# A change to a kernel

A Trainium2 kernel in raw Bass. Each change is traced through the code before it is run; then its result is given, and at the end why.

## The inputs

From the reference program:

~~~python
kernel_name = 'mk_macaron_d2_jaxref_r8_bc59e0'
~~~

The reference program's inputs, by name, type and shape:

~~~text
L0_attn_x: float32 [8, 256, 128]
L0_attn_w_in: float32 [8, 16, 16]
L0_attn_b_in: float32 [8, 16]
L0_attn_w_a: float32 [8, 16, 16]
L0_attn_b_a: float32 [8, 16]
L0_attn_a_param: float32 [128]
L0_ffn_Wr: float32 [8, 128]
L0_ffn_W1: float32 [8, 512, 128]
L0_ffn_b1: float32 [8, 512]
L0_ffn_W2: float32 [8, 128, 512]
L0_ffn_b2: float32 [8, 128]
L1_attn_Wqkv: float32 [128, 384]
L1_attn_bqkv: float32 [384]
L1_attn_Wproj: float32 [128, 128]
L1_attn_bproj: float32 [128]
L1_attn_w1: float32 [1, 32]
L1_attn_b1: float32 [32]
L1_attn_w2: float32 [32, 16]
L1_attn_b2: float32 [16]
L1_attn_c_param: float32 []
L1_attn_L_multiplier: float32 []
L1_ffn_Wqkv: float32 [6, 128, 3072]
L1_ffn_q_scale: float32 [6, 64]
L1_ffn_k_scale: float32 [6, 64]
L1_ffn_Wo: float32 [6, 1024, 128]
L1_ffn_ln_g: float32 [6, 128]
L1_ffn_ln_b: float32 [6, 128]
L1_ffn_W1: float32 [6, 128, 682]
L1_ffn_b1: float32 [6, 682]
L1_ffn_W2: float32 [6, 341, 128]
L1_ffn_b2: float32 [6, 128]
~~~

## The kernel

This version passes the check below. Parts that the changes do not touch are left out, as marked.

~~~python
import numpy as np
import concourse.bass as bass
from concourse import mybir
from contextlib import ExitStack
FP32 = mybir.dt.float32
BF16 = mybir.dt.bfloat16
FP32R = mybir.dt.float32r
ALU = mybir.AluOpType
ACT = mybir.ActivationFunctionType
AX = mybir.AxisListType
P = 128
B, T = 8, 256
# ... lines 13 to 21 left out
NH, HD, BW = 16, 8, 32
HV = HD + 2
INIT_L = 512.0
DEPTH, HEADS, DH, WIN = 6, 16, 64, 32
INNER = HEADS * DH
DI = int(P * 4 * 2 / 3)
HG = 4
GJ = HEADS // HG
UP = 2 * GJ
NP = B // 2
UL = NP * UP
# ... lines 33 to 120 left out
def moe_phase(nc, res, d, M, XN):
    bank, ident = res["bank"], res["ident"]
    with ExitStack() as ctx:
# ... lines 124 to 151 left out
        up, act_d, down, weighed, added = sem("moe_up"), sem("moe_act"), sem("moe_down"), sem("moe_weighed"), sem("moe_added")
# ... lines 153 to 156 left out
        with nc.Block() as block:
# ... lines 158 to 176 left out
            def _(act):
                act.wait_ge(dch, 2)
                nc.scalar.activation(pr[:, :, :], lg[:, :, :], ACT.Exp).then_inc(lgd, 1)
                for q in range(TILES // 4):
                    act.wait_ge(combT_d, q + 1)
                    nc.scalar.activation(combT[:, q * CH:(q + 1) * CH], bank[1 + q][0:EXPERTS, :],
                                         ACT.Copy).then_inc(combT_e, 1)
            @block.vector
            def _(dve):
# ... lines 186 to 190 left out
                L = bank[0][:, 0:TE].rearrange("p (t e) -> p t e", e=EXPERTS)
# ... lines 192 to 220 left out
        with nc.Block() as block:
# ... lines 222 to 236 left out
            def _(pe):
# ... lines 238 to 245 left out
                def out(e, par, c, first):
# ... lines 247 to 252 left out
                    i.then_inc(down, 1)
                def pair(k, first):
                    for par in range(2):
                        for c in range(NC):
                            hidden(k * 2 + par, par, c, first)
                            if c:
                                out(k * 2 + par, par, c - 1, first)
                            elif par or not first:
                                e_before = k * 2 + (par - 1)
                                out(e_before, 1 - par, NC - 1, False)
                pair(0, True)
                with pe.Fori(1, EXPERTS // 2) as k:
                    pair(k, False)
                out(EXPERTS - 1, 1, NC - 1, False)
            @block.scalar
            def _(act):
                def gelus(e, par, c, first):
                    if not (first and c < 2 and par == 0):
                        act.wait_ge(down, idx(e, c) - 1)
                    if c == 0:
                        act.wait_ge(w_ld[par], (e - par) * 24 + 48)
                    for f in range(FB):
                        act.wait_ge(up, idx(e, c) * FB + (f + 1))
                        nc.scalar.activation(H[:, c % 2, f * CH:(f + 1) * CH], bank[f][:, :], ACT.Gelu,
                                             bias=bb[:, par, f:f + 1]).then_inc(act_d, 1)
                def pair(k, first):
                    for par in range(2):
                        for c in range(NC):
                            gelus(k * 2 + par, par, c, first)
                pair(0, True)
                with act.Fori(1, EXPERTS // 2) as k:
                    pair(k, False)
            @block.vector
            def _(dve):
                def weigh(k, par, c, first):
                    e = k * 2 + par
                    if c == 0:
                        dve.wait_ge(cb_ld[par], k * 16 + 16)
                        dve.wait_ge(w_ld[par], k * 48 + 48)
                    dve.wait_ge(down, idx(e, c) + 1)
                    if not (first and par == 0 and c < 2):
                        dve.wait_ge(added, idx(e, c) - 1)
                    nc.vector.scalar_tensor_tensor(out=tmp[:, c % 2, :], in0=bank[4 + c % 2][:, :],
                                                   scalar=bb[:, par, FB:FB + 1], in1=cbc[:, par, c * CH:(c + 1) * CH],
                                                   op0=ALU.add, op1=ALU.mult).then_inc(weighed, 1)
                for par in range(2):
                    for c in range(NC):
                        weigh(0, par, c, True)
                with dve.Fori(1, EXPERTS // 2) as k:
                    for par in range(2):
                        for c in range(NC):
                            weigh(k, par, c, False)
# ... lines 305 to 430 left out
def local_transformer_phase(nc, res, d, X):
    bank, avg, eps, ident = res["bank"], res["avg"], res["eps"], res["ident"]
    A, TB, V_, PT_, F_, W_ = bank[0:2], bank[2], bank[2], bank[5], bank[6], bank[7]
# ... lines 434 to 437 left out
    with ExitStack() as ctx:
# ... lines 439 to 446 left out
        wraw = sb("lt_wraw", [P, GJ, GROUPCOLS])
# ... lines 448 to 463 left out
        vv = sb("lt_vv", [P, 2, 2, HG * DH])
# ... lines 465 to 476 left out
        wrld, wold = [[sem(f"lt_{n}{j}") for j in range(GJ)] for n in ("wrld", "wold")]
# ... lines 478 to 481 left out
        ptT, ptE, pvd, oTe, wod, xup = [sem("lt_" + n) for n in ("ptT", "ptE", "pvd", "oTe", "wod", "xup")]
        vp, vE, vst, xcd, xsd = [sem("lt_" + n) for n in ("vp", "vE", "vst", "xcd", "xsd")]
        vld = [sem(f"lt_vld{k}") for k in range(4)]
        fmean, fdev, fsq, fvar, flog, frs = [sem("lt_f" + n) for n in ("mean", "dev", "sq", "var", "log", "rs")]
        fn1, fn2, fhi, flo = [sem("lt_f" + n) for n in ("n1", "n2", "hi", "lo")]
        fg, fgd, fa, fhd, fy, fx = [sem("lt_f" + n) for n in ("g", "gd", "a", "hd", "y", "x")]
# ... lines 488 to 496 left out
            sp.dma_start(dst[:, :], src.rearrange("a p n -> (a p) n")).then_inc(s, 16)
        def high_group(act, layer, j):
            act.wait_ge(wrld[j], layer * 16 + 16)
            nc.scalar.activation(wh[:, j * GROUPCOLS:(j + 1) * GROUPCOLS], wraw[:, j, :], ACT.Copy).then_inc(whigh, 1)
        def low_group(pool, layer, j):
            c = slice(j * GROUPCOLS, (j + 1) * GROUPCOLS)
            pool.wait_ge(whigh, layer * GJ + (j + 1))
            nc.gpsimd.tensor_tensor(wl[:, c], wraw[:, j, :], wh[:, c].bitcast(FP32), ALU.subtract).then_inc(wlow, 1)
        def high_up(act, layer):
            act.wait_ge(w1ld, layer * 16 + 16)
            nc.scalar.activation(w1h[:, :], w1[:, :], ACT.Copy).then_inc(w1high, 1)
        def low_up(pool, layer):
            pool.wait_ge(w1high, layer + 1)
            nc.gpsimd.tensor_tensor(w1l[:, :], w1[:, :], w1h[:, :].bitcast(FP32), ALU.subtract).then_inc(w1low, 1)
        with nc.Block() as block:
            @block.sync
            def _(sp):
                for j in range(GJ):
                    load_group(sp, 0, j)
                qs = bass.AP(tensor=d["lt_qs"].tensor, offset=0, ap=[[0, P], [1, DEPTH * 4 * DH]])
                sp.dma_start(gl[:, :, :].rearrange("p k n -> p (k n)"), qs).then_inc(qsld, 16)
                sp.wait_ge(ipad, 1)
                sp.dma_start(d["v_scratch"][:, 0:WIN, :].rearrange("n p c -> p n c"),
                             vv[0:WIN, :, :, :].rearrange("p n t c -> p (n t) c")).then_inc(ist, 16)
                load_columns(sp, w1, "lt_w1", 0, 0, w1ld)
                for j in range(GJ):
# ... lines 523 to 528 left out
            def _(act):
                for j in range(GJ):
# ... lines 531 to 542 left out
            def _(pool):
                nc.gpsimd.memset(vv[0:WIN, :, :, :], 0.0).then_inc(ipad, 1)
                nc.gpsimd.memset(qkT[:, :, :, 0:WIN], 0.0)
                for j in range(GJ):
                    low_group(pool, 0, j)
                low_up(pool, 0)
        def unit(layer, s):
            while s < 0:
                layer, s = layer - 1, s + UL
            while s >= UL:
                layer, s = layer + 1, s - UL
            if isinstance(layer, int) and not 0 <= layer < DEPTH:
                return None
            return layer, s
        def back(u, k):
            return unit(u[0], u[1] - k)
        def ahead(u, k):
            return unit(u[0], u[1] + k) or (DEPTH - 1, UL - 1)
        def pair(layer, p):
            u = unit(layer, p * UP)
            return u and (u[0], u[1] // UP)
        def chunk(layer, s, after):
            return None if (s - after) % UP else pair(layer, (s - after) // UP)
        def next_layer(layer, s, after, j):
            u = unit(layer, s - after - j)
            return None if u is None or u[1] or (isinstance(layer, int) and layer == DEPTH) else u[0] + 1
        def upto(eng, s, u, n=1, per=1):
            if u is not None:
                eng.wait_ge(s, u[0] * (UL * per) + (u[1] * per + n))
        def upto_pair(eng, s, c, n=1, per=1):
            if c is not None:
                eng.wait_ge(s, c[0] * (NP * per) + (c[1] * per + n))
        def level(eng, u):
            if u is None or isinstance(u[0], int):
                return u and u[0] * UL + (u[1] + 1)
            return eng.compute_val(u[0] * UL + (u[1] + 1))
        def level_pair(eng, c):
            n = c[0] * (4 * NP) + (4 * c[1] + 4)
            return n if isinstance(n, int) else eng.compute_val(n)
        def stream(eng, slot, tail):
            for s in range(UL):
                slot(0, s)
            with eng.Fori(1, DEPTH) as layer:
                for s in range(UL):
                    slot(layer, s)
            for s in range(tail):
                slot(DEPTH, s)
        def batch(u):
            return u[1] // GJ
# ... lines 592 to 595 left out
        with nc.Block() as block:
            @block.sync
            def _(sp):
                def spread(u):
                    k = u[1] % 4
                    upto(sp, vE, u)
                    rows = d["v_scratch"][k, WIN:WIN + T, :]
                    sp.dma_start(rows.rearrange("(t p) c -> p t c", t=2), vv[:, u[1] % 2, :, :]).then_inc(vst, 16)
                    upto(sp, vst, u, 16, 16)
# ... lines 605 to 608 left out
                def reload(layer, s):
                    later = not (isinstance(layer, int) and layer == 0)
                    if s == 16:
                        for j in range(GJ):
                            sp.wait_ge(wlow, layer * GJ + (j + 1))
                            load_group(sp, layer + 1, j)
                    if later and 2 <= s < 2 + GJ:
                        upto(sp, wod, unit(layer, s - 2 - GJ))
# ... lines 617 to 620 left out
                    if later and s == 8:
                        sp.wait_ge(fn2, layer * NP)
                        load_columns(sp, fva, "lt_fv", layer, 0, fvald)
                    if later and s == 16:
                        sp.wait_ge(fx, layer * (4 * NP))
                        load_columns(sp, fvb, "lt_fv", layer, 2, fvbld)
                        sp.wait_ge(fy, layer * NP)
                        load_columns(sp, w2, "lt_w2", layer, 0, w2ld)
                def slot(L, s):
                    u1 = unit(L, s - 1)
                    if u1:
                        spread(u1)
                    if not isinstance(L, int) or L < DEPTH:
                        reload(L, s)
                stream(sp, slot, 1)
                for j in range(GJ):
                    sp.wait_ge(wrld[j], 16 * (DEPTH + 1))
            @block.tensor
            def _(pe):
                def project(u, t):
                    j, half = u[1] % GJ, batch(u) % 2
# ... lines 642 to 644 left out
                    if u[1] < GJ:
                        pe.wait_ge(wlow, u[0] * GJ + (j + 1))
                    upto(pe, sqd[t], back(u, 1))
                    upto(pe, rotd[t], back(u, 1), 2, 2)
                    c = slice(j * GROUPCOLS, j * GROUPCOLS + 512)
                    exact_product(nc, A[t][:, :], x, (wh[:, c], wl[:, c])).then_inc(qkp[t], 1)
                def turn(u, t):
                    upto(pe, qkd[t], u)
                    if t == 0:
                        upto(pe, vE, u)
                    else:
                        upto(pe, tE[0], u)
                    for q in range(4):
                        ins = nc.tensor.transpose(TB[:, q * P:(q + 1) * P], t1[:, u[1] % 2, t, q * P:(q + 1) * P], ident[:, :])
                    ins.then_inc(tT[t], 1)
                def values(u):
                    j, half = u[1] % GJ, batch(u) % 2
                    upto(pe, tE[1], back(u, 1))
                    c = slice(j * GROUPCOLS + 512, (j + 1) * GROUPCOLS)
                    for t in range(2):
                        ins = exact_product(nc, V_[:, t * HG * DH:(t + 1) * HG * DH],
                                            (xh[:, half, t, :], xl[:, half, t, :]), (wh[:, c], wl[:, c]))
                    ins.then_inc(vp, 1)
                def scores(u):
                    par = u[1] % 2
                    here, read, taken = level(pe, u), level(pe, back(u, 1)), level(pe, back(u, 3))
# ... lines 671 to 687 left out
                def turn_weights(u):
                    pe.wait_ge(vld[u[1] % 4], u[0] * (UL * 8) + (u[1] // 4 * 32 + 32))
                    if u[1] % UP == 5:
                        upto_pair(pe, fgd, pair(u[0], (u[1] - 13) // UP), 2, 3)
                    upto(pe, pnd, u)
                    upto(pe, ptE, back(u, 1))
                    for c in range(4):
                        ins = nc.tensor.transpose(PT_[:, c * P:(c + 1) * P],
                                                  pb[:, u[1] % 4, 2 * c:2 * c + 2, :].rearrange("p r k -> p (r k)"), ident[:, :])
                    ins.then_inc(ptT, 1)
                def weigh(u):
                    k = u[1] % 4
                    read, taken, turned = level(pe, ahead(u, 2)), level(pe, back(u, 1)), level(pe, u)
# ... lines 701 to 715 left out
                    ins.then_inc(pvd, 1)
                def merge(u):
                    j = u[1] % GJ
                    if u[1] < GJ:
                        pe.wait_ge(wold[j], u[0] * 16 + 16)
                    upto(pe, oTe, u)
                    if j == 0 and unit(u[0], u[1] - 1):
                        pe.wait_ge(xup, u[0] * (2 * B) + 2 * batch(u))
                    for r in range(2):
                        ins = nc.tensor.matmul(W_[:, 0:T], wo[:, (2 * j + r) * P:(2 * j + r + 1) * P], oT[:, u[1] % 2, r, :],
                                               start=(j == 0 and r == 0), stop=(j == GJ - 1 and r == 1), skip_group_check=True)
                    ins.then_inc(wod, 1)
                def mean(c):
                    upto_pair(pe, fhd, pair(c[0], c[1] - 1), 2, 3)
# ... lines 730 to 743 stand in the diff
                        upto_pair(pe, fgd, c, 1, 3)
                    if c[1] == 0:
                        pe.wait_ge(w1low, c[0] + 1)
                    into = PT_ if k == 1 else F_
                    exact_product(nc, into[0:n, :], (w1h[:, DI + o:DI + o + n], w1l[:, DI + o:DI + o + n]),
                                  (rh[:, :], rl[:, :])).then_inc(fg, 1)
                def linear(c, k):
                    o, n = DB[k]
                    if k == 0:
                        upto_pair(pe, fgd, c, 3, 3)
# ... lines 754 to 760 stand in the diff
                def down(c):
                    upto_pair(pe, fhd, c, 3, 3)
                    if c[1] == 0:
                        pe.wait_ge(w2ld, c[0] * 16 + 16)
                    upto_pair(pe, fhd, c, 3, 3)
                    for k, (o, n) in enumerate(DB):
                        ins = nc.tensor.matmul(F_[:, :], w2[0:n, k * P:(k + 1) * P], hh[0:n, k, :], start=(k == 0), stop=(k == 2))
# ... lines 768 to 818 stand in the diff
                def square_of(u, t):
                    upto(act, qkp[t], u)
                    upto(act, ssd[t], back(u, 1))
                    nc.scalar.activation(sq[:, t, :], A[t][:, :], ACT.Square).then_inc(sqd[t], 1)
                def take_turned(u, t):
                    upto(act, tT[t], u)
                    upto(act, simd, back(u, 2))
                    nc.scalar.activation(qkT[:, u[1] % 2, :, WIN + t * P:WIN + (t + 1) * P],
                                         TB.rearrange("p (a n) -> p a n", a=4), ACT.Copy).then_inc(tE[t], 1)
                def first_guess(u):
# ... lines 829 to 832 left out
                    upto(act, rnd, back(u, 2))
                    nc.scalar.activation(y0[:, par, :], y0[:, par, :], ACT.Exp, scale=-0.5,
                                         bias=res["ln1024"][:, 0:1]).then_inc(y0d, 1)
                def exponentials(u, e):
                    par = u[1] % 2
                    upto(act, mxd, u)
                    upto(act, rdd, back(u, 2))
                    for c in range(4 * e, 4 * e + 4):
                        p = pb[:, u[1] % 4, c, :]
                        ins = nc.scalar.activation(p, p, ACT.Exp, bias=mx[:, par, c:c + 1], accum_out=sm[:, par, c:c + 1])
                    ins.then_inc(expd, 1)
                def take_weights(u):
                    upto(act, ptT, u)
# ... lines 846 to 856 stand in the diff
                    nc.scalar.activation(oT[:, u[1] % 2, :, :], O2, ACT.Copy).then_inc(oTe, 1)
                def square_deviation(c):
                    upto_pair(act, fdev, c)
                    nc.scalar.activation(sqf[:, :], dev[:, :], ACT.Square).then_inc(fsq, 1)
                def inverse_deviation(c):
                    upto_pair(act, fvar, c)
                    nc.scalar.activation(sqf[:, :], F_[:, :], ACT.Ln, bias=eps[:, 0:1]).then_inc(flog, 1)
                    upto_pair(act, flog, c)
                    upto_pair(act, flo, pair(c[0], c[1] - 1))
                    nc.scalar.activation(rs[:, :], sqf[:, :], ACT.Exp, scale=-0.5).then_inc(frs, 1)
                def high(c):
                    upto_pair(act, fn2, c)
                    upto_pair(act, fa, pair(c[0], c[1] - 1), 3, 3)
                    nc.scalar.activation(rh[:, :], rs[:, :], ACT.Copy).then_inc(fhi, 1)
                def gelus(c):
                    if c[1] == 0:
                        act.wait_ge(fvbld, c[0] * 16 + 16)
                    for k, (o, n) in enumerate(DB):
                        upto_pair(act, fg, c, (1, 2, 3)[k], 3)
                        upto_pair(act, fhd, pair(c[0], c[1] - 1), k + 1, 3)
                        into = PT_ if k == 1 else F_
# ... lines 878 to 916 stand in the diff
                        high_group(act, next_layer(L, s, 30, 0), 0)
                    if next_layer(L, s, 30, 1) is not None:
                        high_group(act, next_layer(L, s, 30, 1), 1)
                    if next_layer(L, s, 30, 2) is not None:
                        high_group(act, next_layer(L, s, 30, 2), 2)
                    if next_layer(L, s, 30, 3) is not None:
                        high_group(act, next_layer(L, s, 30, 3), 3)
                nc.scalar.preload_act_table_set("natural_log_exp_and_others")
                stream(act, slot, 10)
            @block.vector
            def _(dve):
                def table(u, t, cs):
                    o = (2 * t + cs) * 2 * DH
                    if not isinstance(u[0], int):
                        return tab[:, bass.ds(u[0] * (8 * DH) + o, 2 * DH)]
                    return tab[:, u[0] * 8 * DH + o:u[0] * 8 * DH + o + 2 * DH]
                def sine(u, t):
                    upto(dve, sqd[t], u)
                    upto(dve, padd[t], back(u, 1))
                    a4 = A[t][:, :].rearrange("p (w h u c) -> p w h u c", w=2, u=2, c=DH // 2)
                    o4 = t2[:, t, :].rearrange("p (w h u c) -> p w h u c", w=2, u=2, c=DH // 2)
                    s4 = table(u, t, 1).rearrange("p (w u c) -> p w u c", w=2, u=2).unsqueeze(2).to_broadcast([P, 2, HG, 2, DH // 2])
                    nc.vector.tensor_tensor(o4, a4[:, :, :, ::-1, :], s4, ALU.mult).then_inc(rotd[t], 1)
                def cosine(u, t):
                    upto(dve, sqd[t], u)
                    upto(dve, tT[t], back(u, 2))
                    c3 = table(u, t, 0).rearrange("p (w c) -> p w c", w=2).unsqueeze(2).to_broadcast([P, 2, HG, DH])
                    nc.vector.tensor_tensor(t1[:, u[1] % 2, t, :].rearrange("p (w h c) -> p w h c", w=2, c=DH),
                                            A[t][:, :].rearrange("p (w h c) -> p w h c", w=2, c=DH), c3, ALU.mult).then_inc(rotd[t], 1)
                def lengths(u, t):
                    upto(dve, sqd[t], u)
                    nc.vector.tensor_reduce(ss[:, u[1] % 2, 8 * t:8 * t + 8], sq[:, t, :].rearrange("p (h c) -> p h c", c=DH),
                                            AX.X, ALU.add).then_inc(ssd[t], 1)
                def floor(u):
                    upto(dve, ssd[0], u)
                    upto(dve, ssd[1], u)
                    nc.vector.tensor_tensor(vm[:, u[1] % 2, :], ss[:, u[1] % 2, :], res["tiny"][:, :], ALU.max).then_inc(vmd, 1)
                def newton(u):
# ... lines 955 to 960 left out
                    upto(dve, qkd[0], back(u, 2))
                    upto(dve, qkd[1], back(u, 2))
                    nc.vector.scalar_tensor_tensor(out=rn[:, par, :], in0=yb[:, par, :], scalar=-3.0, in1=y0[:, par, :],
                                                   op0=ALU.add, op1=ALU.mult).then_inc(rnd, 1)
                def mask_scores(u):
                    upto(dve, simd, u)
                    upto(dve, ptT, back(u, 4))
                    nc.vector.tensor_tensor(pb[:, u[1] % 4, :, :].rearrange("p (e g) k -> p e g k", e=2), S2,
                                            mask[:, :, :].unsqueeze(1).to_broadcast([P, 2, 4, 2 * WIN]), ALU.add).then_inc(mskd, 1)
                def maxima(u):
                    upto(dve, mskd, u)
                    upto(dve, expd, back(u, 2), 2, 2)
                    nc.vector.tensor_reduce(mx[:, u[1] % 2, :], pb[:, u[1] % 4, :, :], AX.X, ALU.max, negate=True).then_inc(mxd, 1)
                def inverse_sums(u):
# ... lines 975 to 980 stand in the diff
                        x = X[lo:lo + 64, batch(u) * XS + sh:batch(u) * XS + sh + T]
                        nc.vector.tensor_tensor(x, W_[lo:lo + 64, 0:T], x, ALU.add).then_inc(xup, 1)
                def deviation(c):
                    upto_pair(dve, fmean, c)
                    nc.vector.tensor_tensor(two(dev[:, :]), xs(c), two(F_[:, :]), ALU.subtract).then_inc(fdev, 1)
                def normalise(c):
                    upto_pair(dve, frs, c)
                    if c[1] == 0:
                        dve.wait_ge(fvald, c[0] * 16 + 16)
                    nc.vector.tensor_tensor(rs[:, :], dev[:, :], rs[:, :], ALU.mult).then_inc(fn1, 1)
                    upto_pair(dve, fn1, c)
                    nc.vector.tensor_scalar(rs[:, :], rs[:, :], fva[:, 0:1], fva[:, 1:2], ALU.mult, ALU.add).then_inc(fn2, 1)
                def product(c, k):
                    o, n = DB[k]
                    upto_pair(dve, fa, c, k + 1, 3)
                    upto_pair(dve, fgd, c, k + 1, 3)
                    upto_pair(dve, fy, pair(c[0], c[1] - 1))
                    nc.vector.scalar_tensor_tensor(out=hh[0:n, k, :], in0=F_[0:n, :], scalar=fvb[0:n, 1 + k:2 + k],
                                                   in1=gl[0:n, k, :], op0=ALU.add, op1=ALU.mult).then_inc(fhd, 1)
                def update(c):
                    upto_pair(dve, fy, c)
                    for i in range(2):
                        for lo, sh in ((0, 0), (64, 1)):
                            b = 2 * c[1] + i
                            x = X[lo:lo + 64, b * XS + sh:b * XS + sh + T]
# ... lines 1006 to 1053 stand in the diff
                    half = b % 2
                    x = X[:, b * XS:b * XS + T]
                    nc.gpsimd.tensor_copy(xh[:, half, :, :].rearrange("p t n -> p (t n)"), x).then_inc(xcd, 1)
                    nc.gpsimd.tensor_copy(xc[:, :], x).then_inc(xcd, 1)
                    pool.wait_ge(xcd, layer * (2 * B) + (2 * b + 2))
                    nc.gpsimd.tensor_tensor(xl[:, half, :, :].rearrange("p t n -> p (t n)"), xc[:, :],
                                            xh[:, half, :, :].rearrange("p t n -> p (t n)").bitcast(FP32),
                                            ALU.subtract).then_inc(xsd, 1)
                def next_batch(u):
                    if u[1] % GJ == 1:
                        n = unit(u[0], u[1] - 1 + GJ)
                        if n is None:
                            return
                        read, c = level(pool, back(u, 2)), pair(n[0] - 1, n[1] // UP)
                        ready = c and level_pair(pool, c)
                        pool.wait_ge(xsd, 1)
                        if read is not None:
                            pool.wait_ge(vp, read)
                        if ready is not None:
                            pool.wait_ge(fx, ready)
                        split_batch(n[0], batch(n))
                def add_turned(u, t):
                    upto(pool, rotd[t], u, 2, 2)
                    o = t1[:, u[1] % 2, t, :]
                    nc.gpsimd.tensor_tensor(o, o, t2[:, t, :], ALU.add).then_inc(padd[t], 1)
                def normalise_qk(u, t):
                    upto(pool, rnd, u)
                    upto(pool, padd[t], u)
                    o = t1[:, u[1] % 2, t, :].rearrange("p (h c) -> p h c", c=DH)
                    nc.gpsimd.tensor_tensor(o, o, rn[:, u[1] % 2, 8 * t:8 * t + 8].unsqueeze(2).to_broadcast([P, 8, DH]),
                                            ALU.mult).then_inc(qkd[t], 1)
                def normalise_weights(u):
                    upto(pool, rdd, u)
                    o = pb[:, u[1] % 4, :, :]
                    nc.gpsimd.tensor_tensor(o, o, rd[:, u[1] % 2, :].unsqueeze(2).to_broadcast([P, 8, 2 * WIN]),
                                            ALU.mult).then_inc(pnd, 1)
                def low(c):
                    upto_pair(pool, fhi, c)
# ... lines 1092 to 1115 stand in the diff
                        low_group(pool, next_layer(L, s, 30, 1), 1)
                    if next_layer(L, s, 30, 2) is not None:
                        low_group(pool, next_layer(L, s, 30, 2), 2)
                    if next_layer(L, s, 30, 3) is not None:
                        low_group(pool, next_layer(L, s, 30, 3), 3)
                split_batch(0, 0)
                stream(pool, slot, 9)
        clear(nc, sems)
def fire_attention_phase(nc, res, d, M, XN):
# ... lines 1125 to 1129 left out
    with ExitStack() as ctx:
# ... lines 1131 to 1153 left out
        vv = sb("fa_vv", [P, 2, 2, NH, HV])
        S = sb("fa_S", [P, 4, 512])
# ... lines 1156 to 1164 left out
        with nc.Block() as block:
# ... lines 1166 to 1177 left out
            def _(pool):
                nc.gpsimd.memset(w2[:, :], 0.0).then_inc(zd, 1)
                nc.gpsimd.memset(vv[:, :, :, :, :], 1.0)
# ... lines 1181 to 1199 left out
        with nc.Block() as block:
# ... lines 1201 to 1207 left out
            def _(dve):
                def distances(r, tiles):
                    if not isinstance(r, int):
                        dve.wait_ge(hd_, r)
                    for i in range(8):
                        ins = nc.vector.tensor_tensor(nd[:, i, :], rel[:, bass.ds(r * -32 + (ROFF - 4 * i), T)]
                                                      if not isinstance(r, int) else rel[:, ROFF - 4 * i:ROFF - 4 * i + T],
# ... lines 1215 to 1228 left out
            def _(act):
                def body(r, tiles):
                    act.wait_ge(ndd, r + 1)
                    if not isinstance(r, int):
# ... lines 1233 to 1236 left out
            def _(pe):
                def body(r, tiles):
                    pe.wait_ge(hd_, r + 1)
                    if not isinstance(r, int):
# ... lines 1241 to 1255 left out
        ptT, ptE, pvd = [sem("fa_" + n) for n in ("ptT", "ptE", "pvd")]
        xbd, projd, qE, kzd, vE = [sem("fa_" + n) for n in ("xbd", "projd", "qE", "kzd", "vE")]
# ... lines 1258 to 1260 left out
        def back(g, k):
            b, i = g
            i -= k
            while i < 0:
                b, i = b - 1, i + G2
            return None if isinstance(b, int) and b < 0 else (b, i)
        def upto(eng, s, q):
            if q is not None:
                eng.wait_ge(s, q[0] * G2 + (q[1] + 1))
# ... lines 1270 to 1276 left out
        def upto_tile(eng, s, tl, k=0):
            if isinstance(tl[0], int) and tl[0] * 4 + tl[1] - k < 0:
                return
            eng.wait_ge(s, tl[0] * 4 + (tl[1] - k + 1))
        def pipeline(eng, slot):
            for i in range(G2):
                slot((0, i), True)
            with eng.Fori(1, B // 2) as b:
                for i in range(G2):
                    slot((b, i), True)
            for i in range(YPR + 1):
                slot((B // 2, i), False)
        def at(g, k, live):
            q = back(g, k)
            return q if q is not None and (live or q[0] == B // 2 - 1 and isinstance(q[0], int)) else None
        with nc.Block() as block:
            @block.gpsimd
            def _(pool):
                def slot(g, live):
                    if live and g[1] % GA == 0:
                        par = g[1] // GA
                        if par or not isinstance(g[0], int):
# ... lines 1299 to 1307 left out
                pipeline(pool, slot)
            @block.tensor
            def _(pe):
                def slot(g, live):
                    if live and g[1] % GA == 1:
                        par = g[1] // GA
                        pe.wait_ge(xbd, g[0] * 2 + (par + 1))
                        if par or not isinstance(g[0], int):
                            pe.wait_ge(kzd, (g[0] * 2 + par) * 4)
                            pe.wait_ge(vE, g[0] * 2 + par)
# ... lines 1318 to 1326 left out
                    if q is not None:
                        upto(pe, expd, q)
                        upto(pe, ptE, back(q, 2))
# ... lines 1330 to 1334 left out
                    if q is not None:
# ... lines 1336 to 1338 left out
                        upto(pe, addd, back(q, 2))
# ... lines 1340 to 1354 left out
                    if q is not None:
# ... lines 1356 to 1358 left out
                        if first:
                            tb = tile_end((q[0], q[1] - q[1] % GA + (GT - 1 if t == 0 else GA - 1)))
                            upto_tile(pe, ond, tb, 1)
                            pe.wait_ge(vE, q[0] * 2 + (par + 1))
                        for k in range(nh):
                            o = bank[4][:, (h0 + k) * HV:(h0 + k + 1) * HV]
                            for kt in range(t + 1):
                                ins = nc.tensor.matmul(o, pT[:, q[1] % 2, k * (t + 1) + kt, :], vv[:, par, kt, h0 + k, :],
                                                       start=(kt == 0), stop=(kt == t), skip_group_check=True)
                        ins.then_inc(pvd, 1)
                pipeline(pe, slot)
            @block.scalar
            def _(act):
                def slot(g, live):
# ... lines 1373 to 1378 left out
                    if q is not None:
                        upto(act, ptT, q)
                        upto(act, pvd, back(q, 2))
                        nc.scalar.activation(pT[:, q[1] % 2, :, :], bank[2 + q[1] % 2][:, :].rearrange("p (h q) -> p h q", h=4),
                                             ACT.Copy).then_inc(ptE, 1)
# ... lines 1384 to 1389 left out
                    if tl is not None:
                        upto_tile(act, oTd, tl)
                        nc.scalar.activation(oT[:, :], bank[5][:, 0:P], ACT.Copy).then_inc(oTe, 1)
# ... lines 1393 to 1397 left out
                pipeline(act, slot)
            @block.vector
            def _(dve):
                def slot(g, live):
                    i, par = g[1] % GA, g[1] // GA
                    if live and i == 1:
                        dve.wait_ge(projd, g[0] * 4 + (2 * par + 2))
                        nc.vector.tensor_tensor(vv[:, par, :, :, 0:HD],
                                                bank[7][:, 0:T].rearrange("p (t h c) -> p t h c", t=2, h=NH),
                                                bv[:, :].rearrange("p (h c) -> p h c", h=NH).unsqueeze(1)
                                                .to_broadcast([P, 2, NH, HD]), ALU.add).then_inc(vE, 1)
# ... lines 1409 to 1418 left out
                    if q is not None:
# ... lines 1420 to 1422 left out
                        upto(dve, ptT, back(q, 4))
# ... lines 1424 to 1429 left out
                    if tl is not None:
                        o = bank[4][:, 0:NH * HV].rearrange("p (h c) -> p h c", h=NH)
                        upto(dve, pvd, q)
# ... lines 1433 to 1443 left out
                pipeline(dve, slot)
# ... lines 1445 to 1523 left out
def kernel(**inputs):
# ... lines 1525 to 1536 left out
    w = g["L1_ffn_Wqkv"].reshape(DEPTH, P, 3, GJ, HG * DH).transpose(0, 1, 3, 2, 4).reshape(DEPTH, P, 3 * INNER)
# ... lines 1538 to 1576 left out
~~~

## The check

Each version is built for the chip and then run in the instruction-level simulator with its race detector on. The run must end, and the outputs must be finite and agree with the reference within bounds. A version can fail by a data race, a semaphore race, a deadlock, NaN or inf, wrong values, a read of memory that it has not written, or a refusal by the build. The simulator fills memory that was never written with NaN and refuses most reads of bytes that still belong to an earlier tile.

## Change 1, to the kernel above

~~~diff
--- before.py
+++ after.py
@@ -730,14 +730,14 @@
                     pe.wait_ge(xup, c[0] * (2 * B) + (4 * c[1] + 4))
                     nc.tensor.matmul(two(F_[:, :]), avg[:, :], xs(c), start=True, stop=True).then_inc(fmean, 1)
                 def variance(c):
-                    upto_pair(pe, fx, pair(c[0], c[1] - 1), 4, 4)
+                    upto_pair(pe, fdev, c, 1, 1)
                     upto_pair(pe, fsq, c)
                     nc.tensor.matmul(F_[:, :], avg[:, :], sqf[:, :], start=True, stop=True).then_inc(fvar, 1)
                 def gate(c, k):
                     o, n = DB[k]
                     upto_pair(pe, flo, c)
                     if k == 0:
-                        upto_pair(pe, flog, c, 1, 1)
+                        upto_pair(pe, fx, pair(c[0], c[1] - 1), 4, 4)
                     elif k == 1:
                         upto(pe, ptE, unit(c[0], UP * c[1] + 12))
                     else:
@@ -754,7 +754,7 @@
                     elif k == 1:
                         upto_pair(pe, fhd, c, 1, 3)
                     else:
-                        upto_pair(pe, fdev, pair(c[0], c[1] + 1), 1, 1)
+                        upto_pair(pe, flog, pair(c[0], c[1] + 1), 1, 1)
                         if pair(c[0], c[1] + 1) is None:
                             upto_pair(pe, fhd, c, 2, 3)
                     exact_product(nc, F_[0:n, :], (w1h[:, o:o + n], w1l[:, o:o + n]), (rh[:, :], rl[:, :])).then_inc(fa, 1)
@@ -768,51 +768,50 @@
                     ins.then_inc(fy, 1)
                 def slot(L, s):
                     u0, u1, u2, u4, u5 = unit(L, s), unit(L, s - 1), unit(L, s - 2), unit(L, s - 4), unit(L, s - 5)
-                    c = chunk(L, s, 18)
-                    if c:
-                        linear(c, 0)
-                    c = chunk(L, s, 23)
-                    if c:
-                        down(c)
+                    c = chunk(L, s, 17)
+                    if c:
+                        gate(c, 1)
+                    c = chunk(L, s, 13)
+                    if c:
+                        mean(c)
                     if u0:
                         project(u0, 0)
+                        project(u0, 1)
+                    c = chunk(L, s, 17)
+                    if c:
+                        gate(c, 2)
+                    c = chunk(L, s, 23)
+                    if c:
+                        down(c)
+                    if u2:
+                        turn(u2, 0)
+                    c = chunk(L, s, 17)
+                    if c:
+                        linear(c, 0)
                     c = chunk(L, s, 18)
                     if c:
                         linear(c, 1)
+                    if u5:
+                        weigh(u5)
+                    c = chunk(L, s, 14)
+                    if c:
+                        variance(c)
                     if u2:
                         turn(u2, 1)
+                    if u4:
+                        turn_weights(u4)
                     if u5:
-                        weigh(u5)
+                        merge(u5)
+                    if u2:
+                        scores(u2)
+                    c = chunk(L, s, 16)
+                    if c:
+                        gate(c, 0)
                     if u1:
                         values(u1)
-                    if u0:
-                        project(u0, 1)
-                    c = chunk(L, s, 17)
-                    if c:
-                        gate(c, 1)
                     c = chunk(L, s, 22)
                     if c:
                         linear(c, 2)
-                    if u2:
-                        scores(u2)
-                    c = chunk(L, s, 15)
-                    if c:
-                        variance(c)
-                    if u5:
-                        merge(u5)
-                    c = chunk(L, s, 17)
-                    if c:
-                        gate(c, 2)
-                    if u1:
-                        turn(u1, 0)
-                    if u4:
-                        turn_weights(u4)
-                    c = chunk(L, s, 16)
-                    if c:
-                        gate(c, 0)
-                    c = chunk(L, s, 13)
-                    if c:
-                        mean(c)
                 stream(pe, slot, 16)
             @block.scalar
             def _(act):
@@ -846,11 +845,6 @@
                     upto(act, pvd, back(u, 2))
                     nc.scalar.activation(pT[:, u[1] % 2, :, :], PT_.rearrange("p (c q) -> p c q", c=4),
                                          ACT.Copy).then_inc(ptE, 1)
-                def take_values(u):
-                    upto(act, vp, u)
-                    upto(act, vst, back(u, 2), 16, 16)
-                    upto(act, pvd, back(u, 4))
-                    nc.scalar.activation(vv[:, u[1] % 2, :, :], V_.rearrange("p (t c) -> p t c", t=2), ACT.Copy).then_inc(vE, 1)
                 def take_output(u):
                     upto(act, pvd, u)
                     upto(act, wod, back(u, 2))
@@ -878,39 +872,36 @@
                         nc.scalar.activation(gl[0:n, k, :], into[0:n, :], ACT.Gelu, bias=fvb[0:n, 4 + k:5 + k]).then_inc(fgd, 1)
                     nc.scalar.preload_act_table_set("natural_log_exp_and_others")
                 def slot(L, s):
-                    u0, u1, u2, u3, u4, u5 = unit(L, s), unit(L, s - 1), unit(L, s - 2), unit(L, s - 3), unit(L, s - 4), unit(L, s - 5)
+                    u0, u2, u3, u4, u5 = unit(L, s), unit(L, s - 2), unit(L, s - 3), unit(L, s - 4), unit(L, s - 5)
+                    c = chunk(L, s, 16)
+                    if c:
+                        high(c)
+                    c = chunk(L, s, 17)
+                    if c:
+                        gelus(c)
                     if s == 15 and not isinstance(L, int):
                         high_up(act, L)
+                    if u0:
+                        square_of(u0, 0)
+                    c = chunk(L, s, 14)
+                    if c:
+                        square_deviation(c)
+                    if u2:
+                        take_turned(u2, 0)
+                    if u0:
+                        square_of(u0, 1)
+                    if u5:
+                        take_output(u5)
                     if u2:
                         take_turned(u2, 1)
-                    c = chunk(L, s, 16)
-                    if c:
-                        high(c)
-                    if u0:
-                        square_of(u0, 0)
-                    if u5:
-                        take_output(u5)
+                    c = chunk(L, s, 14)
+                    if c:
+                        inverse_deviation(c)
+                    if u4:
+                        take_weights(u4)
                     if u3:
                         exponentials(u3, 0)
-                    if u1:
-                        take_values(u1)
-                    if u0:
-                        square_of(u0, 1)
-                    c = chunk(L, s, 17)
-                    if c:
-                        gelus(c)
-                    c = chunk(L, s, 14)
-                    if c:
-                        square_deviation(c)
-                    if u3:
                         exponentials(u3, 1)
-                    c = chunk(L, s, 15)
-                    if c:
-                        inverse_deviation(c)
-                    if u1:
-                        take_turned(u1, 0)
-                    if u4:
-                        take_weights(u4)
                     if u0:
                         first_guess(u0)
                     if next_layer(L, s, 30, 0) is not None:
@@ -975,6 +966,11 @@
                     upto(dve, expd, u, 2, 2)
                     upto(dve, pnd, back(u, 2))
                     nc.vector.reciprocal(rd[:, u[1] % 2, :], sm[:, u[1] % 2, :]).then_inc(rdd, 1)
+                def take_values(u):
+                    upto(dve, vp, u)
+                    upto(dve, vst, back(u, 2), 16, 16)
+                    upto(dve, pvd, back(u, 4))
+                    nc.vector.tensor_copy(vv[:, u[1] % 2, :, :], V_.rearrange("p (t c) -> p t c", t=2)).then_inc(vE, 1)
                 def update_x(u):
                     upto(dve, wod, u)
                     for lo, sh in ((0, 0), (64, 1)):
@@ -1006,48 +1002,48 @@
                             nc.vector.scalar_tensor_tensor(out=x, in0=F_[lo:lo + 64, i * T:(i + 1) * T], scalar=fvb[lo:lo + 64, 0:1],
                                                            in1=x, op0=ALU.add, op1=ALU.add).then_inc(fx, 1)
                 def slot(L, s):
-                    u0, u2, u3, u5 = unit(L, s), unit(L, s - 2), unit(L, s - 3), unit(L, s - 5)
+                    u0, u1, u2, u3, u5 = unit(L, s), unit(L, s - 1), unit(L, s - 2), unit(L, s - 3), unit(L, s - 5)
+                    if u3:
+                        maxima(u3)
+                    if u1:
+                        newton(u1)
+                    c = chunk(L, s, 17)
+                    if c:
+                        product(c, 0)
+                    c = chunk(L, s, 15)
+                    if c:
+                        normalise(c)
                     if u0:
                         lengths(u0, 0)
+                        cosine(u0, 0)
+                        lengths(u0, 1)
+                        sine(u0, 1)
+                        floor(u0)
+                    if u5 and u5[1] % GJ == GJ - 1:
+                        update_x(u5)
+                    if u0:
+                        sine(u0, 0)
+                        cosine(u0, 1)
                     c = chunk(L, s, 18)
                     if c:
                         product(c, 1)
-                    if u0:
-                        cosine(u0, 0)
-                        sine(u0, 0)
+                    if u1:
+                        take_values(u1)
+                    c = chunk(L, s, 22)
+                    if c:
+                        product(c, 2)
                     if u2:
                         mask_scores(u2)
-                    c = chunk(L, s, 22)
-                    if c:
-                        product(c, 2)
-                    if u0:
-                        cosine(u0, 1)
-                        lengths(u0, 1)
-                    if u5 and u5[1] % GJ == GJ - 1:
-                        update_x(u5)
-                    c = chunk(L, s, 17)
-                    if c:
-                        product(c, 0)
                     c = chunk(L, s, 13)
                     if c:
                         deviation(c)
-                    if u0:
-                        floor(u0)
                     if u3:
                         inverse_sums(u3)
-                    c = chunk(L, s, 15)
-                    if c:
-                        normalise(c)
-                    if u2:
-                        maxima(u2)
-                    if u0:
-                        sine(u0, 1)
-                        newton(u0)
-                    c = chunk(L, s, 22)
+                    c = chunk(L, s, 23)
                     if c:
                         update(c)
                 dve.wait_ge(fvbld, 16)
-                stream(dve, slot, 15)
+                stream(dve, slot, 16)
             @block.gpsimd
             def _(pool):
                 def split_batch(layer, b):
@@ -1092,24 +1088,22 @@
                     upto_pair(pool, fa, pair(c[0], c[1] - 1), 3, 3)
                     nc.gpsimd.tensor_tensor(rl[:, :], rs[:, :], rh[:, :].bitcast(FP32), ALU.subtract).then_inc(flo, 1)
                 def slot(L, s):
-                    u0, u1, u2, u4 = unit(L, s), unit(L, s - 1), unit(L, s - 2), unit(L, s - 4)
+                    u0, u1, u3 = unit(L, s), unit(L, s - 1), unit(L, s - 3)
+                    c = chunk(L, s, 16)
+                    if c:
+                        low(c)
                     if s == 15 and not isinstance(L, int):
                         low_up(pool, L)
-                    if u2:
-                        normalise_qk(u2, 1)
-                    if u4:
-                        normalise_weights(u4)
-                    if u1:
-                        add_turned(u1, 0)
-                    c = chunk(L, s, 16)
-                    if c:
-                        low(c)
                     if u1:
                         normalise_qk(u1, 0)
+                        normalise_qk(u1, 1)
+                    if u0:
+                        add_turned(u0, 0)
+                        add_turned(u0, 1)
+                    if u3:
+                        normalise_weights(u3)
                     if u0:
                         next_batch(u0)
-                    if u1:
-                        add_turned(u1, 1)
                     if next_layer(L, s, 30, 0) is not None:
                         low_group(pool, next_layer(L, s, 30, 0), 0)
                     if next_layer(L, s, 30, 1) is not None:
~~~

### Trace

1. Hunks in order.
 - PE `variance`: its wait on `fx` of pair c-1 becomes `fdev` of c (bank 6, `F_`). `gate(c,0)` takes the `fx` wait in place of `flog`.
 - PE `linear(c,2)`: waits on `flog` of pair c+1 instead of `fdev`.
 - PE `slot`: full reorder. `turn(·,0)` moves from u1 to u2, `variance` from offset 15 to 14, `linear(c,0)` from 18 to 17. `linear(c,2)` becomes the last call.
 - ACT: `take_values` leaves. `take_turned(·,0)` moves to u2 and `inverse_deviation` to 14. `high_up` now follows `high` and `gelus`.
 - DVE: gains `take_values` as `tensor_copy` (bank 2 to `vv`). `newton` moves to u1, `maxima` to u3, `update` to offset 23, and the tail grows from 15 to 16.
 - Pool: `add_turned` moves to u0, `normalise_qk` to u1, `normalise_weights` to u3.

2. Bank 6 across pairs. For base 8c the PE issues mean at +13, variance +14, gate0 +16, gate2 and linear0 +17, linear1 +18, linear2 +22, down +23. The next pair has mean at +21, variance at +22 (before linear2 in the slot) and gate0 at +24. Is every overwrite of `F_` held behind the last reader?
 - Variance waits for `fdev` and `fsq` of c.
 - Linear2 waits for `flog` of c+1, which is the Ln reading the variance.
 - Down waits for `fhd` 3, and gate0 of c+1 for `fx` 4 of c.
 - Gate2 and linear0 follow `fgd`; linear1 and mean follow `fhd` 1 and 2.
 The last pair has no successor, and `upto_pair(pe, fhd, c, 2, 3)` covers it.

3. Bank 2, shared by `TB` and `V_`. Values(u) runs at the end of slot u+1 after `tE[1]` of u-1. Turn(u,0) in slot u+2 waits for `vE` of u, and turn(u,1) for `tE[0]`. The new copy reads PSUM and writes SBUF on VectorE, which is legal; its three waits (`vp`, `vst`, `pvd`) travel with it. Bank 2 is serialised.

4. Bank 5. Gate1 in slot 8c+17 waits for `ptE` of unit 8c+12, taken in ACT slot 8c+16. `turn_weights` of 8c+13 in the same slot waits for `fgd` 2 of the pair. That closes.

5. Deadlock, at slot 17 of a pair. ACT `gelus` needs gate2. PE reaches gate2 after both projects of unit 17, which need `sqd` and `rotd` of unit 16, from slot 16. DVE `product(c,0)` needs linear0, which needs `qkd[0]` and `vE` of unit 15, both from slot 16. At slot 22, DVE `product(c,2)` needs linear2, the last PE call, which needs `flog` of c+1 from ACT slot 22. ACT gets there after `fdev` from DVE slot 21, variance, and `pvd` for `take_output`. The printed waits ahead of PE's linear2 ask for nothing that DVE issues after product2. No cycle shows.

6. Tails. Update of (5,3) falls at 24+23=47, tail slot 15; DVE's tail of 16 reaches it. Down is also tail slot 15 on PE. Gelus falls at 41, tail slot 9, within ACT's 10. Low falls at 40, tail slot 8, within Pool's 9.

7. DVE newton one slot later. `floor(u)` overwrites `vm[u%2]`; newton(u-2) ran in slot u-1, and `floor(u)` is ordered behind it through Pool's `normalise_qk(u-2)`, which waits for `rnd`, and the `padd` wait of `sine(u, 1)`. `rn[par]` waits for `qkd` of u-2. The opening lines of `newton` and `first_guess` are left out; nothing printed is against the move.

8. Removed ACT waits: `take_values` carried `vp`. Does `high_group` for the next layer now overwrite `wh` under a reader? Group 0 is written at slot 30, and its last readers are project(28) and values(28), in PE slots 28 and 29. ACT slot 30 has waited for `qkp[t]` of unit 30, issued after values(28) on PE. The Trainium skill's TensorE page states that matmuls start and complete in program order, so this write is covered.

9. The same question for `high_up`. It runs at `s == 15` of each layer L≥1 and writes `w1h`, with the single wait `act.wait_ge(w1ld, layer * 16 + 16)`. PE's readers of `w1h` are the gates and linears. The last reader of layer L-1's values is linear2 of (L-1,3): 24+22=46, so slot 14 of L.

10. Before the change, linear2 in PE slot 14 preceded `turn(u1, 0)` and `turn_weights(u4)`. ACT slot 14 had `take_turned(u1, 0)` (waits `tT[0]` of 13) and `take_weights(u4)` (waits `ptT` of 10) near its end. Those PE results come after linear2, so high_up in slot 15 was ordered behind it.

11. After the change linear2 is the last call of PE slot 14. ACT's waits in slot 14 include: `qkp` of 14, `fdev`, `tT` of 12, `pvd` of 9, `fsq`'s chain to `fvar` and `flog` of (L,0), `ptT` of 10, `mxd` of 11, and for `first_guess` the floor of 14; its others ask for work of earlier slots. PE sources among these are issued before linear2. `maxima` and `floor` on DVE precede `product(c, 2)`, the op that waits for `fa` 3. In slot 15 neither `high` (offset 16) nor `gelus` (17) fires, so `high_up` is ACT's first act there. `high(c)`, with its wait on `fa` 3 of the previous pair, comes only in slot 16.

12. Could `w1ld` supply the order? The load's lines in `reload` are left out. The load refills staging `w1`, not `w1h`. They stand between the wo loads (slots 2 to 5) and the `s == 8` block. If the load issues at such an early slot, a wait there for `fa` of slot 14 would stall SP's `spread` before units that slot 14 needs. Only a load that SP issues behind linear2 would order it. No printed line does.

13. Consequence: ACT may rewrite `w1h` with layer L's weights while PE reads the third block of layer L-1. In fact linear2 starts only after ACT's own `flog`, so the two sit close in time. `low_up` on Pool waits only for `w1high`, so `w1l` has the same exposure.

14. Weighing: bank reuse, tails and engine cycles hold. The fault met first is the unordered `w1h` write against linear2 of the previous layer's last pair, at slot 15 of layer 1. The forecast is a data race in SBUF, with residual doubt only over the unseen w1 load lines.

Verdict before the run: it fails with a data race (chance of passing: 21 in 100).

### Result

The version failed with a data race.

~~~text
RaceCondition: Single-core race (core 0)
WRITE(lt_w1h_8) without proper synchronization with prior op READ(lt_w1h_8) which is PE instruction #4664, but this WRITE is only synchronized with PE instructions through #4622.
Prior Instruction I-8850 :  PE Matmult out=[dt.float32@ps_set+3072:[[4096, 85], [1, 512]]] in=[dt.float32r@lt_rl_8_set:[[512, 128], [1, 512]], dt.float32r@lt_w1h_8_set+256:[[682, 128], [1, 85]]] start_tensor_calc=False stop_tensor_calc=False tile_size=(128, 128) tile_position=(0, 0) 
Current Instruction I-13102 : ACT Activation wait:S[lt_w1ld_8]>=R[Activation_tmp_12518] out=[dt.float32r@lt_w1h_8_set:[[682, 128], [1, 682]]] in=[dt.float32@lt_w1_8_set:[[682, 128], [1, 682]], 0, 1, 0] func=ActivationFunctionType.Copy  update:S[lt_w1high_8]++1
~~~

## Trying a fix

Steps 9 to 13 found this. PE #4664 reads `lt_w1h` from column 256, 85 wide, with `lt_rl`: `linear(c, 2)`. ACT's `high_up` write is ordered only through PE #4622. It needs a wait on the previous pair's third `fa`, which also protects `w1l` through `w1high`.

~~~diff
--- before.py
+++ after.py
@@ -881,4 +881,5 @@
                         gelus(c)
                     if s == 15 and not isinstance(L, int):
+                        upto_pair(act, fa, pair(L, -1), 3, 3)
                         high_up(act, L)
                     if u0:
~~~

`pair(L, -1)` is the last pair of layer L-1, so the wait asks for `fa` at L * 12, reached by its `linear(c, 2)` in PE slot 14. That call needs ACT only up to slot 14, so no cycle appears. Later `fa` increments follow the counted ones on PE. The remaining risk is a second fault in the reorder, hidden by this one, chiefly at left-out waits. Chance of passing: 82 in 100.

The patched version passed the check.

The run confirms that the added wait closes the race, and that no second fault shows in the simulator; the patched version was not run on a chip. The patch cures the fault and keeps the whole reorder. It gives up the overlap of ACT's `high_up` with `linear(c, 2)`, and that overlap was the fault. The next ACT call in slot 15, `square_of(u0, 0)`, waits for `qkp[0]` of unit 15, which PE raises after `linear(c, 2)` in any case.

## Why change 1 failed

The rule, from the message and the Trainium skill's overview page, is that engines run independently, so a write needs a semaphore path, direct or through other operations, from earlier reads of the same bytes on other engines. Before the change, ACT's slot-14 waits for `tT[0]` and `ptT` supplied that path without naming `fa`, because PE raised both after `linear(c, 2)`. On a chip, next-layer weights could enter the product; no chip was run.

The trace in hindsight. The forecast was right. Steps 10 and 11 decided it: the earlier order's cover, then ACT's remaining slot-14 waits, those on PE met by work issued ahead of the last call and those on DVE by work issued ahead of `product(c, 2)`. Step 12 reasoned about the left-out w1 load; the race report settles that this load did not supply the order. Step 7 rested partly on the left-out opening of `newton` and `first_guess`. The last sentence of step 13 ends falsely with "so `w1l` has the same exposure". In slot 14 Pool's `normalise_weights(u3)` waits for `rdd` of unit 11, which DVE's `inverse_sums(u3)` raises after `product(c, 2)`, the op that waits for `fa` 3. So `low_up` in slot 15 was ordered behind linear2 even in the failing version.

To carry over. When a reordering changes which operations follow a buffer's last reader on its engine, check each cross-engine overwrite of that buffer for a semaphore path, direct or through other engines, that still reaches this reader, especially where the old order came only through operations issued after it.
